# A change to a kernel

A Trainium2 kernel in raw Bass. Each change is traced through the code before it is run; then its result is given, and at the end why.

## The inputs

The reference program's inputs, by name, type and shape:

~~~text
x: float32 [4, 512, 128]
ctx_1024: float32 [4, 32, 128]
mask_Bx1xSxS2_ik1: int32 [4, 1, 512, 32]
g_xattn: float32 [4]
g_ffn: float32 [4]
L0_xattn_Wq: float32 [128, 128]
L0_xattn_bq: float32 [128]
L0_xattn_Wk: float32 [128, 128]
L0_xattn_bk: float32 [128]
L0_xattn_Wv: float32 [128, 128]
L0_xattn_bv: float32 [128]
L0_xattn_Wo: float32 [128, 128]
L0_xattn_bo: float32 [128]
L0_ffn_ln_scale: float32 [128]
L0_ffn_ln_bias: float32 [128]
L0_ffn_gate_w: float32 [8, 128]
L0_ffn_Wg: float32 [8, 128, 256]
L0_ffn_Wu: float32 [8, 128, 256]
L0_ffn_Wd: float32 [8, 256, 128]
L0_ffn_sWg: float32 [128, 256]
L0_ffn_sWu: float32 [128, 256]
L0_ffn_sWd: float32 [256, 128]
L1_xattn_ln1_g: float32 [128]
L1_xattn_ln1_b: float32 [128]
L1_xattn_ln2_g: float32 [128]
L1_xattn_ln2_b: float32 [128]
L1_xattn_Wq: float32 [128, 128]
L1_xattn_Wk: float32 [128, 128]
L1_xattn_Wv: float32 [128, 128]
L1_xattn_Wfc: float32 [128, 128]
L1_ffn_router_w: float32 [128, 8]
L1_ffn_w1: float32 [8, 128, 512]
L1_ffn_w2: float32 [8, 512, 128]
L1_ffn_bias: float32 [1, 1, 128]
L2_xattn_Wv: float32 [8, 8]
L2_xattn_Wk: float32 [8, 8]
L2_xattn_Wq: float32 [8, 8]
L2_xattn_Wout: float32 [128, 128]
L2_xattn_bout: float32 [128]
L2_ffn_router_w: float32 [8, 128]
L2_ffn_expert_bias: float32 [8]
L2_ffn_w1: float32 [8, 256, 128]
L2_ffn_w3: float32 [8, 256, 128]
L2_ffn_w2: float32 [8, 128, 256]
L2_ffn_sw1: float32 [2, 256, 128]
L2_ffn_sw3: float32 [2, 256, 128]
L2_ffn_sw2: float32 [2, 128, 256]
L3_xattn_Wq: float32 [128, 128]
L3_xattn_bq: float32 [128]
L3_xattn_Wv: float32 [128, 128]
L3_xattn_bv: float32 [128]
L3_ffn_Wr: float32 [128, 8]
L3_ffn_W1: float32 [8, 128, 512]
L3_ffn_b1: float32 [8, 512]
L3_ffn_W2: float32 [8, 512, 128]
L3_ffn_b2: float32 [8, 128]
~~~

## The kernel

This version passes the check below. Parts that the changes do not touch are left out, as marked.

~~~python
import concourse.bass as bass
from concourse import mybir
from contextlib import ExitStack
F32 = mybir.dt.float32
BF16 = mybir.dt.bfloat16
I32 = mybir.dt.int32
U32 = mybir.dt.uint32
ALU = mybir.AluOpType
ACT = mybir.ActivationFunctionType
AX = mybir.AxisListType
P = 128
B, S, D, KEYS = 4, 512, 128, 32
TOK = B * S
NTILE = TOK // P
NG = B
GT = S // P
HEADS, HD = 16, 8
HC = P // KEYS
NC = HEADS // HC
VW = HC * HD + HC
E = 8
EPS = 1e-5
LAYERS = 4
TOPK = [2, 2, 2, 1]
WIDE = 512
FC = [2, 4, 2, 4]
CAP = TOK // E
SEG = 2 * E
REGION = TOK + P
ROW = P + 1
NOWHERE = 2 * TOK
TILES = [(k * TOK + E * (P - 1)) // P for k in TOPK]
TILES[1] = SEG * CAP // P
MAXT = max(TILES)
RING = 4
TURN = 2 * RING
HEAD = RING + 2
def flamingo(nc, x_d, ctx_d, mask_d, cols_d, rows_d, attnw_d, small_d, w1_d, w2_d, b1_d, b2_d, out_d):
    ctx = ExitStack()
    with ctx:
        def sb(name, shape, dt=F32):
            return ctx.enter_context(nc.sbuf_tensor(name, shape, dt))
        def sem(name):
            return ctx.enter_context(nc.semaphore(name))
        x = sb("x", [P, NTILE, D])
        ctx_sb = sb("ctx_sb", [P, D])
        ctxn = sb("ctxn", [P, D])
        ctxT = sb("ctxT", [P, P])
        ctxTn = sb("ctxTn", [P, P])
        ctxR = sb("ctxR", [P, 2, B, HC, KEYS])
        cols = sb("cols", [P, 10 + 4 * E])
        rows = sb("rows", [P, 5 * P + 8 + 8])
        attnw = sb("attnw", [P, 11, P])
# ... lines 54 to 77 left out
        stat = sb("stat", [P, 2 * GT, 6])
        mv = sb("mv", [P, 2 * GT, 2])
        rstd = sb("rstd", [P, 2 * GT])
# ... lines 81 to 84 left out
        router0 = sb("router0", [P, E])
# ... lines 86 to 131 left out
        ident = sb("ident", [P, P])
        headmask = sb("headmask", [P, HEADS])
        chunkmask = sb("chunkmask", [P, HC])
        before = sb("before", [P, P], BF16)
# ... lines 136 to 148 left out
        bank = [ctx.enter_context(nc.psum_tensor(f"bank{i}", [P, 512], F32)) for i in range(8)]
        slots = nc.dram_tensor("slots", [E * REGION, ROW], F32, kind="Internal").ap()
        slots1 = nc.dram_tensor("slots1", [SEG * CAP, ROW], F32, kind="Internal").ap()
        result = nc.dram_tensor("result", [2 * TOK, D], F32, kind="Internal").ap()
        C = {n: cols[:, i:i + 1] for i, n in enumerate(
            ["bq0", "bk0", "ln1_g", "ln1_b", "ln2_g", "ln2_b", "ffn_g", "ffn_b", "bq3", "bv3"])}
        router = [cols[:, 10 + E * l:10 + E * (l + 1)] for l in range(LAYERS)]
        R = {n: i * P for i, n in enumerate(["bv0", "bo0", "bo2", "bv3", "ffn1"])}
        ebias = rows[:, 5 * P:5 * P + E]
        gates = rows[:, 5 * P + E:5 * P + E + 8]
        WQ = [attnw[:, 0, :], attnw[:, 4, :], blockw[:, 0, :], attnw[:, 9, :]]
        WK = [attnw[:, 1, :], attnw[:, 5, :], blockw[:, 1, :], attnw[:, 10, :]]
        WV = [attnw[:, 2, :], attnw[:, 6, :], blockw[:, 2, :], attnw[:, 10, :]]
        WO = [attnw[:, 3, :], attnw[:, 7, :], attnw[:, 8, :], None]
        SCALE = [HD ** -0.5, HD ** -0.5, D ** -0.5, 1.0]
        ld_ctx = sem("ld_ctx")
        ld_x = sem("ld_x")
        ld_more_x = sem("ld_more_x")
        ld_small = sem("ld_small")
# ... lines 168 to 186 left out
        Z = {n: sem(n) for n in names}
# ... lines 188 to 193 left out
        def grown(per_layer, l):
            return sum(per_layer[:l])
        PRE = [TILES[0], 0, TILES[2], 0]
        STAGED = [TILES[0], 0, TILES[2], TILES[3]]
        def tile_base(l, counts=TILES):
            return grown(counts, l)
        def ring_base(l, q, n=RING):
            return 16 * sum(len(range(q, TILES[i], n)) for i in range(l))
        def g_at(l, g):
            return l * NG + g
        def n_at(l, n):
            return l * NTILE + n
        PERIOD = [4, 4, 4, 3]
        AT = [dict(combine=-8, stats=-8, scale=-7, tokens=-6, context=-5, queries=-3.5, stats_r=7, scale_r=7,
                   tokens_r=10, logits=10, pick=11, ranks=12, scatter=12,
                   place=13, next_context=18),
              dict(combine=-9, stats=-7.5, scale=-7, tokens=-4, queries=-3, stats_r=7,
                   scale_r=8, tokens_r=10, logits=10, pick=11, ranks=11, scatter=11, place=12, next_context=18),
              dict(combine=-9, stats=-7, scale=-6, tokens=-5, queries=-4, stats_r=7, scale_r=8, tokens_r=9,
                   logits=10, pick=11, ranks=12, scatter=12, place=13, next_context=20),
              dict(combine=-11.5, stats=-11.5, scale=-6, tokens=-5, queries=-5, stats_r=4, scale_r=5, tokens_r=7,
                   logits=8, pick=9, ranks=9, place=10, scatter=11)]
        BANK_R = [(1, 1, 1), (1, 1, 1), (1, 1, 1), (1, 3, 5)]
        GROUPS = range(NG)
        NSH = [1, 0, 2, 0]
        FIRST_PART = [20, 0, 24, 0]
        AHEAD = [2, 0, 2, 0]
        LATE_AT = [[-10] * 5 + [-9], [], [-12] * 4 + [-11] * 3 + [-6, -5, -4], []]
        def parts_of(l, groups):
            parts = []
            for g in groups:
                parts += [(g, i) for i in range(2 * NSH[l])]
                if g > groups[0]:
                    parts.insert(len(parts) - 2 * NSH[l] + 1, (g - 1, 2 * NSH[l]))
            return parts + [(groups[-1], 2 * NSH[l])] if len(groups) else parts
        def shared_parts(l):
            return parts_of(l, range(AHEAD[l])) if NSH[l] else []
        def late_parts(l):
            return parts_of(l, range(AHEAD[l], NG)) if NSH[l] else []
        def shared_slot(l, g):
            return 2 * (g % 2) if NSH[l] == 1 else 0
        def last_step(l):
            return int(max(AT[l]["place"], AT[l]["scatter"] + 3) + 0.5) + PERIOD[l] * (NG - 1)
        def walk(l, tile, pieces, part=None):
            for s in range(int(min(AT[l].values())) - 1, last_step(l) + 1):
                for now in (s - 0.5, s):
                    if now == s:
                        tile(l, s)
                    for distance, groups, piece in pieces:
                        g, rest = divmod(now - distance, PERIOD[l])
                        if rest == 0 and g in groups:
                            piece(l, int(g))
                if part is not None and l and NSH[l - 1]:
                    for at, (g, i) in zip(LATE_AT[l - 1], late_parts(l - 1)):
                        if at == s:
                            part(l - 1, g, i)
                if part is not None and FIRST_PART[l] <= s < FIRST_PART[l] + len(shared_parts(l)):
                    part(l, *shared_parts(l)[s - FIRST_PART[l]])
        def rest_of_parts(l, part, between=None):
            rest = shared_parts(l)[max(0, last_step(l) + 1 - FIRST_PART[l]):]
            for g, i in rest[:1]:
                part(l, g, i)
            if between is not None:
                between(l)
            for g, i in rest[1:]:
                part(l, g, i)
        def numbers(engine, table, start, n, top):
            return nc.values_load_multi_w_load_instructions(
                table[0:1, bass.ds(start, n) if not isinstance(start, int) else slice(start, start + n)],
                engines=[engine], min_val=0, max_val=top,
                skip_runtime_bounds_check_because="the table's entries are clamped when it is made")[1]
        def steps(tiles, step, engine=None):
            e = {}
            for s in range(tiles + 2):
                if s < tiles and engine is not None:
                    e[s] = s // RING if engine[1] == 1 else numbers(engine[0], tab_e, s, 1, E - 1)[0]
                step(s, e)
                e.pop(s - 2, None)
        block = ctx.enter_context(nc.Block())
        @block.sync
        def _(sp):
            x_rows = x_d.rearrange("(t p) d -> p t d", p=P)
            sp.dma_start(ctx_sb[:], ctx_d).then_inc(ld_ctx, 16)
            sp.dma_start(x[:, 0:GT], x_rows[:, 0:GT]).then_inc(ld_x, 16)
            sp.dma_start(cols[:], cols_d).then_inc(ld_small, 16)
            sp.dma_start(attnw[:, 0:4], attnw_d[:, 0:4]).then_inc(ld_small, 16)
            sp.dma_start(rows[:], rows_d.to_broadcast([P, 5 * P + 16])).then_inc(ld_small, 16)
            sp.dma_start(x[:, GT:], x_rows[:, GT:]).then_inc(ld_more_x, 16)
            sp.dma_start(mask_i, mask_d).then_inc(ld_mask, 16)
            sp.dma_start(attnw[:, 4:], attnw_d[:, 4:]).then_inc(ld_attn, 16)
            sp.dma_start(w1[0][:], w1_d[0]).then_inc(ld_w[0], 16)
            sp.dma_start(w2[0][:, 0:(E + 1) * 2], w2_d[0]).then_inc(ld_w[0], 16)
            sp.wait_ge(const, 1)
            sp.dma_start(slots1.rearrange("(t p) d -> p t d", p=P),
                         zeros[:].unsqueeze(1).to_broadcast([P, SEG * CAP // P, ROW])).then_inc(zero_done, 16)
            for h in range(HEADS):
                sp.dma_start(small[h * HD:(h + 1) * HD], small_d).then_inc(ld_heads, 16)
# ... lines 291 to 293 left out
            for l in range(LAYERS):
# ... lines 295 to 306 left out
                def load(s, r):
                    q = s % RING
                    if s >= RING:
                        sp.wait_ge(Z["t_x"], s + (base - RING + 1))
                        sp.wait_ge(Z["t_id"], s + (base - RING + 1))
                    sp.dma_start(xg[:, q, :], src[bass.ds(r, P), :]).then_inc(filled[q], 16)
                def starts(first, n):
                    if l == 1:
                        return [(first + i) * P for i in range(n)]
                    return numbers(mybir.EngineType.SP, tab_r, first, n, E * REGION - P)
# ... lines 317 to 331 left out
                if l == 1:
                    sp.dma_start(b1[:], b1_d).then_inc(ld_w[3], 16)
                    sp.dma_start(b2, b2_d.to_broadcast([P, E * D])).then_inc(ld_w[3], 16)
            for g in range(NG):
                sp.wait_ge(Z["x_done"], g + 1)
# ... lines 337 to 340 left out
        def _(pool):
# ... lines 342 to 383 left out
            def own(instruction):
                selfs[0] += 1
                instruction.then_inc(Z["p_self"], 1)
                pool.wait_ge(Z["p_self"], selfs[0])
            def roots(lo, hi, done, twice=False):
                pool.tensor_scalar(shift[:, lo:hi], mv[:, lo:hi, 0], -1.0, None, ALU.mult)
                if twice:
                    own(pool.tensor_scalar(rstd[:, lo:hi], mv[:, lo:hi, 1], 1 + EPS, EPS * EPS, ALU.mult, ALU.add))
                else:
                    own(pool.tensor_scalar(rstd[:, lo:hi], mv[:, lo:hi, 1], EPS, None, ALU.add))
                own(pool.tensor_tensor(rstd[:, lo:hi], rstd[:, lo:hi], minus_half[:, lo:hi], ALU.pow))
                pool.tensor_tensor(shift[:, lo:hi], shift[:, lo:hi], rstd[:, lo:hi],
                                   ALU.mult).then_inc(done, 1)
            def root(l, g):
                pool.wait_ge(Z["a_stat"], g_at(l, g) + 1)
                if g_at(l, g):
                    pool.wait_ge(Z["a_sc"], g_at(l, g))
                roots(0, GT, Z["a_root"], twice=l == 1)
# ... lines 402 to 414 left out
            def scatter_rows(k, half):
                def scatter(l, g):
                    if k >= TOPK[l]:
                        return
                    pool.wait_ge(Z["r_pos"], g_at(l, g) + 1)
                    if k == 1:
                        pool.wait_ge(Z["r_rows"], g_at(l, g) + 1)
                    if l == 1 and g == 0 and k == half == 0:
                        pool.wait_ge(zero_done, 16)
                    for t in range(g * GT + half * GT // 2, g * GT + (half + 1) * GT // 2):
                        pool.indirect_dma_start(
                            out=(slots1 if l == 1 else slots)[:, :],
                            out_offset=bass.IndirectOffsetOnAxis(ap=pos[:, t, k:k + 1], axis=0),
                            in_=pay[:, k, t, :], in_offset=None,
                            bounds_check=(SEG * CAP if l == 1 else E * REGION) - 1, oob_is_err=False).then_inc(scat[l], 16)
                return scatter
            def context(l, g):
                pool.wait_ge(Z["c_stat"], 1)
                roots(GT, GT + 1, Z["c_root"])
            for l in range(LAYERS):
                at = AT[l]
                walk(l, lambda l, s: None, [
                    (at["stats"], GROUPS, root),
                    (at["context"] if l == 0 else 0, (0,) if l == 0 else (), context),
                    (at["stats_r"], GROUPS, root_routed),
                    *[(at["scatter"] + 2 * k + half, GROUPS, scatter_rows(k, half))
                      for k in range(TOPK[l]) for half in range(2)]])
                base = tile_base(l)
                for s in range(TILES[l]):
                    pool.wait_ge(Z["t_ysb"], s + (base + 1))
# ... lines 445 to 451 left out
        def _(pe):
            pe.wait_ge(const, 2)
            def context(l, g=0):
                src = ctxTn if l == 1 else ctxT
                out = bank[5]
                if l == 0:
                    pe.wait_ge(ld_ctx, 16)
                    pe.transpose(out[:, 0:P], ctx_sb[:], ident[:])
                    pe.wait_ge(Z["c_norm"], 1)
                    pe.transpose(out[:, P:2 * P], ctxn[:], ident[:]).then_inc(Z["c_t"], 1)
                    pe.wait_ge(Z["c_T"], 1)
                    pe.wait_ge(ld_small, 16 * 3)
                    pe.matmul(out[:, 3 * P:3 * P + E], C["ffn_b"].to_broadcast([P, P]), router[0], start=True, stop=True)
                if l == 1:
                    pe.wait_ge(ld_attn, 16)
                if l == 2:
                    pe.wait_ge(blk_done, 1)
                pe.matmul(out[:, 0:P], WK[l], src[:], start=True, stop=True).then_inc(Z["c_k"], 1)
                if l < 3:
                    for b in range(B):
                        keys = ctxR[:, 1 if l == 1 else 0, b].rearrange("p j k -> p (j k)")
                        last = pe.matmul(bank[6][:, b * P:(b + 1) * P], keys, WV[l], start=True, stop=l != 0)
                        if l == 0:
                            last = pe.matmul(bank[6][:, b * P:(b + 1) * P], ones[:],
                                             rows[0:1, R["bv0"]:R["bv0"] + P], start=False, stop=True)
                else:
                    for b in range(B):
                        pe.matmul(bank[6][0:KEYS, b * P:(b + 1) * P], src[:, b * KEYS:(b + 1) * KEYS], WV[l],
                                  start=True, stop=False)
                        last = pe.matmul(bank[6][0:KEYS, b * P:(b + 1) * P], ones[:, 0:KEYS],
                                         rows[0:1, R["bv3"]:R["bv3"] + P], start=False, stop=True)
                last.then_inc(Z["c_v"], 1)
            def next_context(l, g):
                context(l + 1)
            def transpose_tokens(l, g):
                pe.wait_ge(Z["a_sc"], g_at(l, g) + 1)
                for t in range(GT):
                    last = pe.transpose(bank[0][:, t * P:(t + 1) * P], xn[:, t, :], ident[:])
                last.then_inc(Z["a_xt"], 1)
            def queries(l, g):
                pe.wait_ge(Z["a_xT"], g_at(l, g) + 1)
                if l == g == 0:
                    pe.wait_ge(ld_small, 16 * 3)
                pe.matmul(bank[0][:], WQ[l], xT[:], start=True, stop=True).then_inc(Z["a_q"], 1)
            def tile(l, s):
# ... lines 497 to 542 left out
                if 0 <= s - 2 < NTILE:
                    n, N = s - 2, n_at(l, s - 2)
                    pe.wait_ge(Z["a_o"], N + 1)
                    if N >= 1:
                        pe.wait_ge(Z["a_oT"], N)
                    pe.transpose(bank[5][:, 0:P], o[:, n % 2, :], ident[:]).then_inc(Z["a_ot"], 1)
            def scores3(l, g):
                pe.wait_ge(Z["a_qT"], g_at(l, g) + 1)
                pe.wait_ge(Z["a_sub"], n_at(3, g))
                if g == 0:
                    pe.wait_ge(Z["s_x"], 2 * NG)
                for t in range(GT):
                    last = pe.matmul(bank[2][:, t * KEYS:(t + 1) * KEYS], qT[:, g % 2, t * P:(t + 1) * P],
                                     kT[:, g * KEYS:(g + 1) * KEYS], start=True, stop=True)
                last.then_inc(Z["a_s"], 1)
            def transpose3(l, g):
                pe.wait_ge(Z["a_o"], n_at(3, g) + 1)
                pe.wait_ge(Z["a_pT"], n_at(3, g))
                for t in range(GT):
                    last = pe.transpose(bank[4][0:KEYS, t * P:(t + 1) * P], prob[:, 0, t, :], ident[:])
                last.then_inc(Z["a_pt"], 1)
            def values3(l, g):
                pe.wait_ge(Z["a_pT"], n_at(3, g) + 1)
                pe.wait_ge(Z["a_x"], n_at(3, g))
                for t in range(GT):
                    last = pe.matmul(bank[6][:, t * P:(t + 1) * P], probT[0:KEYS, 0, t, :], v3[:, g, :],
                                     start=True, stop=True)
                last.then_inc(Z["a_pr"], 1)
            def transpose_routed(l, g):
                pe.wait_ge(Z["r_sc"], g_at(l, g) + 1)
                if g_at(l, g) and (l < 3 or g == 0):
                    pe.wait_ge(Z["r_pos"], g_at(l, g))
                elif l == 3:
                    pe.wait_ge(Z["r_xT"], g_at(l, g))
                for t in range(GT):
                    last = pe.transpose(bank[1][:, t * P:(t + 1) * P], pay[:, 0, g * GT + t, 0:D], ident[:])
                last.then_inc(Z["r_xt"], 1)
            def logits(l, g):
                pe.wait_ge(Z["r_xT"], g_at(l, g) + 1)
                if l == 3 and g:
                    pe.wait_ge(Z["r_pick"], g_at(l, g))
                src = xfT[:, g * S:(g + 1) * S]
                w = router[l] if l else router0[:]
                for t in range(GT):
                    last = pe.matmul(bank[BANK_R[l][1]][:, t * E:(t + 1) * E], src[:, t * P:(t + 1) * P], w,
                                     start=True, stop=True)
                last.then_inc(Z["r_lg"], 1)
# ... lines 590 to 594 left out
                def add(out, w, counts, n, start=False, stop=False):
                    if l == 1:
                        return pe.matmul(out, w[:], counts.to_broadcast([P, n, 2, E]), start=start, stop=stop)
                    for k in range(TOPK[l]):
                        last = pe.matmul(out, w[:], counts[:, :, k:k + 1, :].to_broadcast([P, n, 2, E]),
                                         start=start and k == 0, stop=stop and k == TOPK[l] - 1)
                    return last
# ... lines 602 to 614 left out
            def spread_tables(l):
                if l == 1:
                    return
                n = TILES[l]
                pe.wait_ge(Z["m_diag"], max(1, l))
                pe.matmul(bank[BANK_R[l][2]][:, 0:3 * n].rearrange("p (i n) -> p i n", i=3), onesb[:],
                          diagonals[:, :, 0:n], start=True, stop=True).then_inc(Z["m_row"], 1)
# ... lines 622 to 648 left out
            def experts(l):
# ... lines 650 to 654 left out
                def transpose_x(k):
                    q = k % RING
                    pe.wait_ge(filled[q], 16 * (k // RING + 1) + ring_base(l, q))
                    pe.transpose(bank[k % 2][:, 0:P], xg[:, q, 0:D], ident[:]).then_inc(Z["t_x"], 1)
                def first(k, e):
                    p = k % 2
                    pe.wait_ge(Z["t_xT"], k + (base + 1))
                    if l != 1:
                        pe.wait_ge(Z["t_w"], k + (sbase + 1))
                    weights = w1f[:, e * WIDE:(e + 1) * WIDE] if l == 1 else wide[:, p]
                    for c in range(WIDE // P):
                        last = pe.matmul(bank[2 + p][:, c * P:(c + 1) * P], weights[:, c * P:(c + 1) * P], xgT[:, p, :],
                                         start=True, stop=True)
                    last.then_inc(Z["t_h"], 1)
                def second(k, e):
                    pe.wait_ge(Z["t_hid"], k + (base + 1))
                    if l == 1 and k == 0:
                        pe.wait_ge(Z["c_blk"], l + 2)
                    if k >= 2:
                        pe.wait_ge(Z["t_ysb"], k + (base - 1))
                    for c in range(nf):
                        last = pe.matmul(bank[6 + k % 2][:, 0:D], hid[:, k % 2, c * P:(c + 1) * P],
                                         w2f[:, bass.ds(e * (nf * D) + c * D, D)], start=c == 0, stop=c == nf - 1)
                    last.then_inc(Z["t_y"], 1)
                n = TILES[l]
                def step(k, e):
                    if k < n:
                        transpose_x(k)
                    if 0 <= k - 1 < n:
                        first(k - 1, e[k - 1])
                    if 0 <= k - 2 < n:
                        second(k - 2, e[k - 2])
                steps(n, step, (mybir.EngineType.PE, l))
            for l in range(LAYERS):
                three = GROUPS if l == 3 else ()
                at = AT[l]
                walk(l, tile, [
                    (at["context"] if l == 0 else 0, (0,) if l == 0 else (), context),
                    (at["next_context"] if l < 3 else 0, (0,) if l < 3 else (), next_context),
                    (at["tokens"], GROUPS, transpose_tokens),
                    (at["queries"], GROUPS, queries),
                    (0, three, scores3), (2, three, transpose3), (3, three, values3),
                    (at["tokens_r"], GROUPS, transpose_routed),
                    (at["logits"], GROUPS, logits),
# ... lines 699 to 704 left out
        def _(act):
            act.wait_ge(const, 1)
            def preload(function):
                act.activation(unused[:], zeros[:, 0:1], function)
                act.drain()
            def context(l, g=0):
                src = bank[5]
                if l == 0:
                    act.wait_ge(ld_small, 16 * 3)
                    act.activation(tg[:], gates, ACT.Tanh).then_inc(tg_done, 1)
                    preload(ACT.Exp)
                    act.wait_ge(Z["c_t"], 1)
                    act.copy(ctxT[:], src[:, 0:P])
                    act.activation(ctxTn[:], src[:, P:2 * P], ACT.Identity, bias=C["ln1_b"],
                                       scale=C["ln1_g"])
                    act.drain()
                    for i, keys in enumerate((ctxT, ctxTn)):
                        for b in range(B):
                            last = act.copy(ctxR[:, i, b], keys[:, b * KEYS:(b + 1) * KEYS].unsqueeze(1)
                                            .to_broadcast([P, HC, KEYS]))
                    last.then_inc(Z["c_T"], 1)
                act.wait_ge(Z["c_k"], l + 1)
                if l in (0, 3):
                    act.activation(kT[:], src[:, 0:P], ACT.Identity,
                                   bias=C["bk0" if l == 0 else "bv3"]).then_inc(Z["c_kT"], 1)
                else:
                    act.copy(kT[:], src[:, 0:P]).then_inc(Z["c_kT"], 1)
            def next_context(l, g):
                context(l + 1)
            def scale(dst, src, lo, done):
                for t in range(GT):
                    last = act.activation(dst(t), src(t), ACT.Identity, bias=shift[:, lo + t:lo + t + 1],
                                          scale=rstd[:, lo + t:lo + t + 1])
                last.then_inc(done, 1)
            def scale_tokens(l, g):
                act.wait_ge(Z["a_root"], g_at(l, g) + 1)
                if g_at(l, g):
                    act.wait_ge(Z["a_xt"], g_at(l, g))
                scale(lambda t: xn[:, t, :], lambda t: x[:, g * GT + t, :], 0, Z["a_sc"])
            def scale_routed(l, g):
                act.wait_ge(Z["r_root"], g_at(l, g) + 1)
                scale(lambda t: pay[:, 0, g * GT + t, 0:D], lambda t: x[:, g * GT + t, :], GT, Z["r_sc"])
            def copy_tokens(l, g):
                act.wait_ge(Z["a_xt"], g_at(l, g) + 1)
                if g_at(l, g):
                    act.wait_ge(Z["a_q"], g_at(l, g))
                if l == 1:
                    act.activation(xT[:], bank[0][:], ACT.Identity, bias=C["ln2_b"], scale=C["ln2_g"]).then_inc(Z["a_xT"], 1)
                else:
                    act.copy(xT[:], bank[0][:]).then_inc(Z["a_xT"], 1)
            def copy_queries(l, g):
                act.wait_ge(Z["a_q"], g_at(l, g) + 1)
                if l in (0, 3):
                    act.activation(qT[:, g % 2], bank[0][:], ACT.Identity,
                                   bias=C["bq0" if l == 0 else "bq3"]).then_inc(Z["a_qT"], 1)
                else:
                    act.copy(qT[:, g % 2], bank[0][:]).then_inc(Z["a_qT"], 1)
            def tile(l, s):
                if l == 3:
                    return
                if 0 <= s - 1 < NTILE:
                    n, N = s - 1, n_at(l, s - 1)
                    act.wait_ge(Z["a_pt"], N + 1)
                    if N >= 2:
                        act.wait_ge(Z["a_pv"], N - 1)
                    act.copy(probT[:, n % 2].rearrange("p c n -> p (c n)"), bank[4][:]).then_inc(Z["a_pT"], 1)
                if 0 <= s < NTILE:
                    act.wait_ge(Z["a_sub"], n_at(l, s) + 1)
                    act.activation(prob[:, s % 2], prob[:, s % 2], ACT.Exp, scale=SCALE[l]).then_inc(Z["a_exp"], 1)
                if 0 <= s - 2 < NTILE:
                    n, N = s - 2, n_at(l, s - 2)
                    act.wait_ge(Z["a_ot"], N + 1)
                    if N >= 2:
                        act.wait_ge(Z["a_pr"], N - 1)
                    act.copy(oT[:, n % 2, :], bank[5][:, 0:P]).then_inc(Z["a_oT"], 1)
            def exp3(l, g):
                act.wait_ge(Z["a_sub"], n_at(3, g) + 1)
                act.activation(prob[:, 0, 0:GT, :], prob[:, 0, 0:GT, :], ACT.Exp).then_inc(Z["a_exp"], 1)
            def copy3(l, g):
                act.wait_ge(Z["a_pt"], n_at(3, g) + 1)
                act.wait_ge(Z["a_pr"], n_at(3, g))
                act.copy(probT[0:KEYS, 0].rearrange("p t n -> p (t n)"), bank[4][0:KEYS, :]).then_inc(Z["a_pT"], 1)
            def copy_routed(l, g):
                act.wait_ge(Z["r_xt"], g_at(l, g) + 1)
                act.copy(xfT[:, g * S:(g + 1) * S], bank[1][:]).then_inc(Z["r_xT"], 1)
                if TOPK[l] == 2:
                    act.wait_ge(Z["r_sc"], g_at(l, g) + 1)
                    act.copy(pay[:, 1, g * GT:(g + 1) * GT, 0:D],
                             pay[:, 0, g * GT:(g + 1) * GT, 0:D]).then_inc(Z["r_rows"], 1)
            def exp_logits(l):
                act.wait_ge(Z["r_top"], l + 1)
                act.activation(ex[:], ex[:], ACT.Exp).then_inc(Z["r_ex"], 1)
            def shared(l, g, i):
                if i < 2 * NSH[l]:
                    n, c = 2 * (NG * grown(NSH, l) + NSH[l] * g) + i, i % 2
                    act.wait_ge(Z["s_h"], n + 1)
                    if n >= 2:
                        act.wait_ge(Z["s_act"], n - 1)
                    act.activation(gat[:, c, :], bank[2 + c][:], ACT.Silu).then_inc(Z["s_gate"], 1)
                elif (g, i) == late_parts(l)[-1]:
                    preload(ACT.Exp)
            def experts(l):
                base = tile_base(l)
                nf = FC[l]
                def copy_x(k):
                    act.wait_ge(Z["t_x"], k + (base + 1))
                    act.copy(xgT[:, k % 2, :], bank[k % 2][:, 0:P]).then_inc(Z["t_xT"], 1)
                def function(k, e):
                    p = k % 2
# ... lines 814 to 822 left out
                    for c in range(nf):
                        last = act.activation(hid[:, p, c * P:(c + 1) * P], bank[2 + p][:, c * P:(c + 1) * P], ACT.Gelu,
                                              bias=b1[:, bass.ds(e * nf + c, 1)])
                    last.then_inc(Z["t_hid"], 1)
                n = TILES[l]
                def step(k, e):
                    if k < n:
                        copy_x(k)
                    if 0 <= k - 1 < n:
                        function(k - 1, e.get(k - 1))
                steps(n, step, (mybir.EngineType.Activation, l) if l == 3 else None)
            for l in range(LAYERS):
                three = GROUPS if l == 3 else ()
                at = AT[l]
                walk(l, tile, [
                    (at["context"] if l == 0 else 0, (0,) if l == 0 else (), context),
                    (at["next_context"] if l < 3 else 0, (0,) if l < 3 else (), next_context),
                    (at["scale"], GROUPS, scale_tokens),
                    (at["tokens"], GROUPS, copy_tokens),
                    (at["queries"], GROUPS, copy_queries),
                    (0, three, exp3), (2, three, copy3),
                    (at["scale_r"], GROUPS, scale_routed),
                    (at["tokens_r"], GROUPS, copy_routed)], shared)
                exp_logits(l)
                if l in (1, 3):
                    preload(ACT.Gelu_apprx_tanh if l == 1 else ACT.Gelu)
                rest_of_parts(l, shared)
                if l == 3:
# ... lines 851 to 856 left out
        def _(dve):
            dve.wait_ge(const, 2)
            def statistics(g, lo, done):
                dve.drain()
                for t in range(GT):
                    dve.bn_stats(stat[:, lo + t, :], x[:, g * GT + t, :])
                dve.drain()
                for t in range(GT):
                    last = dve.bn_aggr(mv[:, lo + t, :], stat[:, lo + t, :])
                last.then_inc(done, 1)
            def stats(l, g):
                if g_at(l, g):
                    dve.wait_ge(Z["a_root"], g_at(l, g))
                if l == 0 and g < 2:
                    dve.wait_ge((ld_x, ld_more_x)[g], 16)
                statistics(g, 0, Z["a_stat"])
            def stats_routed(l, g):
                if g_at(l, g):
                    dve.wait_ge(Z["r_root"], g_at(l, g))
                if l == 0 and g:
                    dve.wait_ge(Z["r_again"], g)
                elif l == 1 and g == 0:
                    dve.wait_ge(Z["r_again"], NG)
                statistics(g, GT, Z["r_stat"])
            def prepare(l, g):
                dve.wait_ge(ld_mask, 16)
                dve.tensor_scalar(maskT[:], mask_i, 0.0, -1e20, ALU.is_equal, ALU.mult)
                dve.wait_ge(tg_done, 1)
                dve.tensor_scalar(brow[:], rows[:, R["ffn1"]:R["ffn1"] + P], tg[:, 5:6], None, ALU.mult)
            def bias_rows(i, name):
                dve.drain()
                dve.tensor_scalar(bo_left[:, 0], rows[:, R[name]:R[name] + P], 1.0 / KEYS, None, ALU.mult)
                dve.drain()
                for c in range(HC - 1):
                    dve.tensor_copy(bo_parts[:, c], bo_left[:, c])
                    dve.drain()
                    if c + 1 < HC - 1:
                        dve.tensor_tensor(bo_left[:, c + 1], bo_left[:, c], bo_parts[:, c], ALU.subtract)
                    if c == 0:
                        last = dve.tensor_scalar(bo_rows[:, i], bo_parts[:, 0], chunkmask[:, 0:1], None, ALU.mult)
                    else:
                        last = dve.scalar_tensor_tensor(bo_rows[:, i], bo_parts[:, c], chunkmask[:, c:c + 1], bo_rows[:, i],
                                                        ALU.mult, ALU.add)
                    if c + 1 < HC - 1:
                        dve.drain()
                last.then_inc(Z["bo_rows"], 1)
            def context(l, g=0):
                if l == 0:
                    dve.wait_ge(ld_ctx, 16)
                    dve.bn_stats(stat[:, GT, :], ctx_sb[:])
                    dve.drain()
                    dve.bn_aggr(mv[:, GT, :], stat[:, GT, :]).then_inc(Z["c_stat"], 1)
                    dve.wait_ge(Z["c_root"], 1)
                    dve.tensor_scalar(ctxn[:], ctx_sb[:], mv[:, GT, 0:1], rstd[:, GT:GT + 1], ALU.subtract,
                                      ALU.mult).then_inc(Z["c_norm"], 1)
                    dve.tensor_copy(vblk[:, :, :, HC * HD:VW].rearrange("p b c j -> p (b c) j"),
                                    chunkmask[:].unsqueeze(1).to_broadcast([P, B * NC, HC]))
                    dve.wait_ge(ld_small, 16 * 3)
                    dve.tensor_scalar(router0[:], router[0], C["ffn_g"], None, ALU.mult)
                    bias_rows(0, "bo0")
                    bias_rows(1, "bo2")
                if l == 2:
                    dve.wait_ge(ld_heads, 16 * HEADS)
                    for i in range(3):
                        last = dve.tensor_tensor(blockw[:, i, :].rearrange("p (h e) -> p h e", h=HEADS),
                                                 small[:, i, :].unsqueeze(1).to_broadcast([P, HEADS, HD]),
                                                 headmask[:].unsqueeze(2).to_broadcast([P, HEADS, HD]), ALU.mult)
                    last.then_inc(blk_done, 1)
                if l < 3:
                    dve.wait_ge(Z["c_kT"], l + 1)
                    if l == 0:
                        dve.tensor_copy(router0_b[:], bank[5][:, 3 * P:3 * P + E])
                    for b in range(B):
                        dve.tensor_tensor(kblk[:, b],
                                          kT[:, b * KEYS:(b + 1) * KEYS].unsqueeze(1).to_broadcast([P, HEADS, KEYS]),
                                          headmask[:].unsqueeze(2).to_broadcast([P, HEADS, KEYS]), ALU.mult)
                    dve.wait_ge(Z["c_v"], l + 1)
                    for b in range(B):
                        last = dve.tensor_tensor(
                            vblk[:, b, :, 0:HC * HD].rearrange("p c (j d) -> p c j d", j=HC),
                            bank[6][:, b * P:(b + 1) * P].rearrange("p (c j d) -> p c j d", c=NC, j=HC),
                            chunkmask[:].unsqueeze(1).unsqueeze(3).to_broadcast([P, NC, HC, HD]), ALU.mult)
                    last.then_inc(Z["c_blk"], 1)
                else:
                    dve.wait_ge(Z["c_kT"], l + 1)
                    dve.wait_ge(Z["c_v"], l + 1)
                    dve.tensor_copy(v3[:].rearrange("p b d -> p (b d)"), bank[6][0:KEYS, :]).then_inc(Z["c_blk"], 1)
            def next_context(l, g):
                context(l + 1)
            def tile(l, s):
# ... lines 947 to 958 left out
                if soft:
                    N = n_at(l, s)
# ... lines 961 to 965 left out
                if norm:
                    if M >= 2:
                        dve.wait_ge(Z["a_ot"], M - 1)
                    dve.tensor_tensor(o[:, p, :].rearrange("p (c j d) -> p c j d", c=NC, j=HC),
                                      pv[:, :, 0:HC * HD].rearrange("p c (j d) -> p c j d", j=HC),
                                      rinv[:, p, :].rearrange("p (c j) -> p c j", c=NC).unsqueeze(3)
                                      .to_broadcast([P, NC, HC, HD]), ALU.mult).then_inc(Z["a_o"], 1)
                if soft:
                    if N >= 2:
                        dve.wait_ge(Z["a_pt"], N - 1)
                    dve.tensor_tensor(prob[:, s % 2], sc, mx[:, s % 2, :].unsqueeze(2).to_broadcast([P, HEADS, KEYS]),
                                      ALU.subtract).then_inc(Z["a_sub"], 1)
            def soft3(l, g):
                dve.wait_ge(Z["a_s"], n_at(3, g) + 1)
                dve.wait_ge(Z["a_pt"], n_at(3, g))
                sc = bank[2][:, 0:GT * KEYS].rearrange("p (t k) -> p t k", t=GT)
                dve.tensor_reduce(mx[:, 0, 0:GT], sc, AX.X, ALU.max)
                dve.drain()
                dve.tensor_tensor(prob[:, 0, 0:GT, :], sc, mx[:, 0, 0:GT].unsqueeze(2).to_broadcast([P, GT, KEYS]),
                                  ALU.subtract).then_inc(Z["a_sub"], 1)
            def norm3(l, g):
                dve.wait_ge(Z["a_exp"], n_at(3, g) + 1)
                dve.tensor_reduce(rinv[:, 0, 0:GT], prob[:, 0, 0:GT, :], AX.X, ALU.add)
                dve.drain()
                dve.reciprocal(rinv[:, 1, 0:GT], rinv[:, 0, 0:GT])
                dve.drain()
                dve.tensor_tensor(prob[:, 0, 0:GT, :], prob[:, 0, 0:GT, :],
                                  rinv[:, 1, 0:GT].unsqueeze(2).to_broadcast([P, GT, KEYS]),
                                  ALU.mult).then_inc(Z["a_o"], 1)
            def into_x3(l, g):
                dve.wait_ge(Z["a_pr"], n_at(3, g) + 1)
                xs = x[:, g * GT:(g + 1) * GT].rearrange("p t d -> p (t d)")
                dve.scalar_tensor_tensor(xs, bank[6][:], tg[:, 3:4], xs, ALU.mult, ALU.add).then_inc(Z["a_x"], 1)
# ... lines 999 to 1060 left out
            def tables(l):
                dve.tensor_tensor(ex[:], top[:], top[:, :, 0:1].to_broadcast([P, NTILE, 8]),
                                  ALU.subtract).then_inc(Z["r_top"], 1)
                if l == 1:
                    dve.tensor_copy(count[:], bank[1][:, GT * SEG:(GT + 1) * SEG])
# ... lines 1066 to 1138 left out
            def experts(l):
# ... lines 1140 to 1143 left out
                def ids(k):
                    q, i = k % RING, k % TURN
                    dve.wait_ge(filled[q], 16 * (k // RING + 1) + ring_base(l, q))
                    dve.scalar_tensor_tensor(row[:, i:i + 1], xg[:, q, D:D + 1], valid[:, k:k + 1],
                                             away[:, k:k + 1], ALU.mult, ALU.add).then_inc(Z["t_id"], 1)
                def stage(k, e):
                    if k >= 2 and l == 3:
                        dve.wait_ge(Z["t_h"], k + (base - 1))
                    dve.tensor_scalar(wide[:, k % 2, :], w1f[:, bass.ds(e * WIDE, WIDE)], 1.0, None,
                                      ALU.mult).then_inc(Z["t_w"], 1)
                def gate_up(k):
                    p = k % 2
                    dve.wait_ge(Z["t_pre"], k + (pbase + 1))
                    dve.tensor_tensor(hid[:, p, 0:256], pre[:, p, 0:256], bank[2 + p][:, 256:512], ALU.mult).then_inc(Z["t_hid"], 1)
                def copy_y(k, e):
                    p, q = k % 2, k % RING
                    dve.wait_ge(Z["t_y"], k + (base + 1))
                    if k >= RING:
                        dve.wait_ge(put[q], 16 * (k // RING) + ring_base(l, q))
                    if l == 3:
                        dve.tensor_tensor(ysb[:, q, :], bank[6 + p][:, 0:D], b2[:, bass.ds(e * D, D)], ALU.add).then_inc(Z["t_ysb"], 1)
                    else:
                        dve.tensor_copy(ysb[:, q, :], bank[6 + p][:, 0:D]).then_inc(Z["t_ysb"], 1)
                def step(k, e):
                    if k < n:
                        if l != 1:
                            stage(k, e[k])
                        ids(k)
                    if l in (0, 2) and 0 <= k - 1 < n:
                        gate_up(k - 1)
                    if 0 <= k - 2 < n:
                        copy_y(k - 2, e.get(k - 2))
                steps(n, step, (mybir.EngineType.DVE, l) if l != 1 else None)
                weights(l)
            def combine(l, g):
                dve.wait_ge(back[g], 16 * sum(TOPK[:l + 1]))
                dve.drain()
# ... lines 1181 to 1191 left out
            def combine_last(l, g):
                combine(l - 1, g)
            for l in range(LAYERS):
                three = GROUPS if l == 3 else ()
                at = AT[l]
                walk(l, tile, [
                    (0, three, soft3), (1, three, norm3), (4, three, into_x3),
                    (at["combine"], GROUPS if l else (), combine_last),
                    (at["stats"], GROUPS, stats),
                    (at["context"] if l == 0 else 0, (0,) if l == 0 else (), context),
                    (at["next_context"] if l < 3 else 0, (0,) if l < 3 else (), next_context),
                    (1, (0,) if l == 0 else (), prepare),
                    (at["stats_r"], GROUPS, stats_routed),
                    (at["pick"], GROUPS, pick),
                    (at["place"], GROUPS, place_rows)], shared)
                if l == 3:
                    dve.wait_ge(ld_w[3], 16 * 4)
                tables(l)
                rest_of_parts(l, shared)
                experts(l)
            for g in range(NG):
                combine(LAYERS - 1, g)
def kernel(**inputs):
    import numpy as np
# ... lines 1216 to 1219 left out
    def columns(*names):
        return [a[n].reshape(P, 1) for n in names]
    def wide(*parts):
        return c(np.concatenate(parts, axis=2).transpose(1, 0, 2))
    def tall(w):
        e, f, d = w.shape
        return c(w.reshape(e, f // P, P, d).transpose(2, 0, 1, 3).reshape(P, e * (f // P), d))
    def stack(*ws):
        return np.concatenate([w if w.ndim == 3 else w[None] for w in ws], axis=0)
# ... lines 1229 to 1233 left out
    attnw = c(np.stack([a["L0_xattn_Wq"].T, a["L0_xattn_Wk"].T, a["L0_xattn_Wv"].T, a["L0_xattn_Wo"].T,
                        a["L1_xattn_Wq"], a["L1_xattn_Wk"], a["L1_xattn_Wv"], a["L1_xattn_Wfc"],
                        a["L2_xattn_Wout"].T, a["L3_xattn_Wq"], a["L3_xattn_Wv"]], axis=1))
    small = c(np.stack([a["L2_xattn_Wq"].T, a["L2_xattn_Wk"].T, a["L2_xattn_Wv"].T], axis=1))
    T = lambda w: w.transpose(0, 2, 1)
# ... lines 1239 to 1249 left out
    h = {n: nc.dram_tensor(f"in_{n}", v.shape, mybir.dt.from_np(v.dtype), kind="ExternalInput").ap()
         for n, v in arrays.items()}
    out = nc.dram_tensor("out_0", (TOK, D), F32, kind="ExternalOutput").ap()
# ... lines 1253 to 1257 left out
~~~

## The check

Each version is built for the chip and then run in the instruction-level simulator with its race detector on. The run must end, and the outputs must be finite and agree with the reference within bounds. A version can fail by a data race, a semaphore race, a deadlock, NaN or inf, wrong values, a read of memory that it has not written, or a refusal by the build. The simulator fills memory that was never written with NaN and refuses most reads of bytes that still belong to an earlier tile.

## Change 1, to the kernel above

~~~diff
--- before.py
+++ after.py
@@ -204,7 +204,8 @@
         def n_at(l, n):
             return l * NTILE + n
         PERIOD = [4, 4, 4, 3]
-        AT = [dict(combine=-8, stats=-8, scale=-7, tokens=-6, context=-5, queries=-3.5, stats_r=7, scale_r=7,
+        AT = [dict(combine=-8, stats=-8, scale=-5, tokens=-3, context_T=-8, context=-7, queries=-2,
+                   context_stat=1, context_root=2, context_norm=3, context_nT=5, stats_r=7, scale_r=7,
                    tokens_r=10, logits=10, pick=11, ranks=12, scatter=12,
                    place=13, next_context=18),
               dict(combine=-9, stats=-7.5, scale=-7, tokens=-4, queries=-3, stats_r=7,
@@ -273,10 +274,10 @@
         @block.sync
         def _(sp):
             x_rows = x_d.rearrange("(t p) d -> p t d", p=P)
+            sp.dma_start(x[:, 0:GT], x_rows[:, 0:GT]).then_inc(ld_x, 16)
             sp.dma_start(ctx_sb[:], ctx_d).then_inc(ld_ctx, 16)
-            sp.dma_start(x[:, 0:GT], x_rows[:, 0:GT]).then_inc(ld_x, 16)
+            sp.dma_start(attnw[:, 0:4], attnw_d[:, 0:4]).then_inc(ld_small, 16)
             sp.dma_start(cols[:], cols_d).then_inc(ld_small, 16)
-            sp.dma_start(attnw[:, 0:4], attnw_d[:, 0:4]).then_inc(ld_small, 16)
             sp.dma_start(rows[:], rows_d.to_broadcast([P, 5 * P + 16])).then_inc(ld_small, 16)
             sp.dma_start(x[:, GT:], x_rows[:, GT:]).then_inc(ld_more_x, 16)
             sp.dma_start(mask_i, mask_d).then_inc(ld_mask, 16)
@@ -435,7 +436,7 @@
                 at = AT[l]
                 walk(l, lambda l, s: None, [
                     (at["stats"], GROUPS, root),
-                    (at["context"] if l == 0 else 0, (0,) if l == 0 else (), context),
+                    *([(at["context_root"], (0,), context)] if l == 0 else []),
                     (at["stats_r"], GROUPS, root_routed),
                     *[(at["scatter"] + 2 * k + half, GROUPS, scatter_rows(k, half))
                       for k in range(TOPK[l]) for half in range(2)]])
@@ -455,10 +456,6 @@
                 src = ctxTn if l == 1 else ctxT
                 out = bank[5]
                 if l == 0:
-                    pe.wait_ge(ld_ctx, 16)
-                    pe.transpose(out[:, 0:P], ctx_sb[:], ident[:])
-                    pe.wait_ge(Z["c_norm"], 1)
-                    pe.transpose(out[:, P:2 * P], ctxn[:], ident[:]).then_inc(Z["c_t"], 1)
                     pe.wait_ge(Z["c_T"], 1)
                     pe.wait_ge(ld_small, 16 * 3)
                     pe.matmul(out[:, 3 * P:3 * P + E], C["ffn_b"].to_broadcast([P, P]), router[0], start=True, stop=True)
@@ -481,7 +478,14 @@
                         last = pe.matmul(bank[6][0:KEYS, b * P:(b + 1) * P], ones[:, 0:KEYS],
                                          rows[0:1, R["bv3"]:R["bv3"] + P], start=False, stop=True)
                 last.then_inc(Z["c_v"], 1)
+            def context_T(l, g):
+                pe.wait_ge(ld_ctx, 16)
+                pe.transpose(bank[5][:, 0:P], ctx_sb[:], ident[:]).then_inc(Z["c_t"], 1)
+            def context_nT(l, g):
+                pe.wait_ge(Z["c_norm"], 1)
+                pe.transpose(bank[5][:, P:2 * P], ctxn[:], ident[:]).then_inc(Z["c_t"], 1)
             def next_context(l, g):
+                pe.wait_ge(Z["c_T"], 2)
                 context(l + 1)
             def transpose_tokens(l, g):
                 pe.wait_ge(Z["a_sc"], g_at(l, g) + 1)
@@ -689,7 +693,8 @@
                 three = GROUPS if l == 3 else ()
                 at = AT[l]
                 walk(l, tile, [
-                    (at["context"] if l == 0 else 0, (0,) if l == 0 else (), context),
+                    *([(at["context_T"], (0,), context_T), (at["context"], (0,), context),
+                       (at["context_nT"], (0,), context_nT)] if l == 0 else []),
                     (at["next_context"] if l < 3 else 0, (0,) if l < 3 else (), next_context),
                     (at["tokens"], GROUPS, transpose_tokens),
                     (at["queries"], GROUPS, queries),
@@ -712,23 +717,27 @@
                 if l == 0:
                     act.wait_ge(ld_small, 16 * 3)
                     act.activation(tg[:], gates, ACT.Tanh).then_inc(tg_done, 1)
-                    preload(ACT.Exp)
-                    act.wait_ge(Z["c_t"], 1)
-                    act.copy(ctxT[:], src[:, 0:P])
-                    act.activation(ctxTn[:], src[:, P:2 * P], ACT.Identity, bias=C["ln1_b"],
-                                       scale=C["ln1_g"])
-                    act.drain()
-                    for i, keys in enumerate((ctxT, ctxTn)):
-                        for b in range(B):
-                            last = act.copy(ctxR[:, i, b], keys[:, b * KEYS:(b + 1) * KEYS].unsqueeze(1)
-                                            .to_broadcast([P, HC, KEYS]))
-                    last.then_inc(Z["c_T"], 1)
                 act.wait_ge(Z["c_k"], l + 1)
                 if l in (0, 3):
                     act.activation(kT[:], src[:, 0:P], ACT.Identity,
                                    bias=C["bk0" if l == 0 else "bv3"]).then_inc(Z["c_kT"], 1)
                 else:
                     act.copy(kT[:], src[:, 0:P]).then_inc(Z["c_kT"], 1)
+            def repeat_keys(i, keys):
+                act.drain()
+                for b in range(B):
+                    last = act.copy(ctxR[:, i, b], keys[:, b * KEYS:(b + 1) * KEYS].unsqueeze(1)
+                                    .to_broadcast([P, HC, KEYS]))
+                last.then_inc(Z["c_T"], 1)
+            def context_T(l, g):
+                preload(ACT.Exp)
+                act.wait_ge(Z["c_t"], 1)
+                act.copy(ctxT[:], bank[5][:, 0:P])
+                repeat_keys(0, ctxT)
+            def context_nT(l, g):
+                act.wait_ge(Z["c_t"], 2)
+                act.activation(ctxTn[:], bank[5][:, P:2 * P], ACT.Identity, bias=C["ln1_b"], scale=C["ln1_g"])
+                repeat_keys(1, ctxTn)
             def next_context(l, g):
                 context(l + 1)
             def scale(dst, src, lo, done):
@@ -835,7 +844,8 @@
                 three = GROUPS if l == 3 else ()
                 at = AT[l]
                 walk(l, tile, [
-                    (at["context"] if l == 0 else 0, (0,) if l == 0 else (), context),
+                    *([(at["context_T"], (0,), context_T), (at["context"], (0,), context),
+                       (at["context_nT"], (0,), context_nT)] if l == 0 else []),
                     (at["next_context"] if l < 3 else 0, (0,) if l < 3 else (), next_context),
                     (at["scale"], GROUPS, scale_tokens),
                     (at["tokens"], GROUPS, copy_tokens),
@@ -900,21 +910,24 @@
                     if c + 1 < HC - 1:
                         dve.drain()
                 last.then_inc(Z["bo_rows"], 1)
+            def context_stat(l, g):
+                dve.wait_ge(ld_ctx, 16)
+                dve.bn_stats(stat[:, GT, :], ctx_sb[:])
+                dve.drain()
+                dve.bn_aggr(mv[:, GT, :], stat[:, GT, :]).then_inc(Z["c_stat"], 1)
+                dve.wait_ge(ld_small, 16 * 3)
+                dve.tensor_scalar(router0[:], router[0], C["ffn_g"], None, ALU.mult)
+                bias_rows(0, "bo0")
+            def context_norm(l, g):
+                dve.wait_ge(Z["c_root"], 1)
+                dve.tensor_scalar(ctxn[:], ctx_sb[:], mv[:, GT, 0:1], rstd[:, GT:GT + 1], ALU.subtract,
+                                  ALU.mult).then_inc(Z["c_norm"], 1)
+            def more_bias(l, g):
+                bias_rows(1, "bo2")
             def context(l, g=0):
                 if l == 0:
-                    dve.wait_ge(ld_ctx, 16)
-                    dve.bn_stats(stat[:, GT, :], ctx_sb[:])
-                    dve.drain()
-                    dve.bn_aggr(mv[:, GT, :], stat[:, GT, :]).then_inc(Z["c_stat"], 1)
-                    dve.wait_ge(Z["c_root"], 1)
-                    dve.tensor_scalar(ctxn[:], ctx_sb[:], mv[:, GT, 0:1], rstd[:, GT:GT + 1], ALU.subtract,
-                                      ALU.mult).then_inc(Z["c_norm"], 1)
                     dve.tensor_copy(vblk[:, :, :, HC * HD:VW].rearrange("p b c j -> p (b c) j"),
                                     chunkmask[:].unsqueeze(1).to_broadcast([P, B * NC, HC]))
-                    dve.wait_ge(ld_small, 16 * 3)
-                    dve.tensor_scalar(router0[:], router[0], C["ffn_g"], None, ALU.mult)
-                    bias_rows(0, "bo0")
-                    bias_rows(1, "bo2")
                 if l == 2:
                     dve.wait_ge(ld_heads, 16 * HEADS)
                     for i in range(3):
@@ -1198,9 +1211,9 @@
                     (0, three, soft3), (1, three, norm3), (4, three, into_x3),
                     (at["combine"], GROUPS if l else (), combine_last),
                     (at["stats"], GROUPS, stats),
-                    (at["context"] if l == 0 else 0, (0,) if l == 0 else (), context),
+                    *([(at["context"], (0,), context), (at["context_stat"], (0,), context_stat),
+                       (at["context_norm"], (0,), context_norm), (4, (0,), prepare), (6, (0,), more_bias)] if l == 0 else []),
                     (at["next_context"] if l < 3 else 0, (0,) if l < 3 else (), next_context),
-                    (1, (0,) if l == 0 else (), prepare),
                     (at["stats_r"], GROUPS, stats_routed),
                     (at["pick"], GROUPS, pick),
                     (at["place"], GROUPS, place_rows)], shared)
~~~

### Trace

1. The diff, hunk by hunk.
- AT[0]: scale -7→-5, tokens -6→-3, queries -3.5→-2, context -5→-7. New keys are context_T=-8, context_stat=1, context_root=2, context_norm=3 and context_nT=5.
- SP: x[:, 0:GT] is loaded before ctx_sb, and attnw before cols.
- Pool: `context` runs at context_root.
- PE: both context transposes leave `context` for `context_T` (bank5 columns 0:P) and `context_nT` (bank5 columns P:2P). Each increments c_t. `next_context` waits c_T >= 2.
- ACT: the ctxT, ctxTn and ctxR copies move to `context_T` and `context_nT`. Each increments c_T through `repeat_keys`.
- DVE: statistics, router0 and bias row 0 move to step 1, the norm to step 3, `prepare` from 1 to 4, and bias row 1 to step 6.

2. Walk range. `int(min(AT[l].values())) - 1` is -9 for layer 0, so -8 is visited. `last_step` uses only place and scatter, giving 15 + 12 = 27 for layer 0. `divmod(5 - 5, 4)` gives g = 0, so `context_nT` runs once. At 9, g = 1 is outside (0,). In every whole step `tile` is issued before the pieces.

3. SP loads. ld_small still gets three DMAs, and every printed wait asks for the full 48. ld_ctx and ld_x each have one DMA and a wait at 16. The reordering changes no count.

4. The start of the chain.
- PE at -8 waits ld_ctx, transposes into bank5, c_t=1.
- ACT at -8 waits c_t 1, copies ctxT, drains, writes ctxR[0], c_T=1.
- PE at -7 waits c_T 1 and ld_small 48, then writes bank5[:, 3P:3P+E] and bank5[:, 0:P] (c_k=1), and bank6 (c_v=1). ACT's read of bank5 is over by then.
- ACT at -7 runs Tanh and waits c_k 1. It copies kT, c_kT=1.
- DVE at -7 waits c_kT 1, copies router0_b, and makes kblk and vblk.
No cycle here.

5. Could the later scale/tokens/queries deadlock?
- Pool root g0 (-8) needs a_stat 1 from DVE -8.
- ACT scale g0 (-5) needs a_root 1. PE tokens (-3) needs a_sc 1, ACT tokens a_xt 1, PE queries (-2) a_xT 1, ACT queries a_q 1.
- Root g1 (-4) waits a_sc 1. ACT scale g1 (-1) waits a_root 2 and a_xt 1.
- Root g2 (0) waits a_sc 2, and root g3 (4) waits a_sc 3, which ACT gives at step 3.
All producers sit earlier. bank0: PE tokens g1 (step 1) waits a_sc 2, issued by ACT at -1 after its bank0 query copy at -2. ACT is strict FIFO, so that read precedes the write.

6. Context normalisation. DVE step 1: `bn_aggr(...).then_inc(Z["c_stat"], 1)`. Pool step 2 waits c_stat 1, with root g2 already passed. DVE step 3 waits c_root 1, then c_norm=1. Does `stats_routed` overwrite mv[:, GT] too early? It runs on DVE at step 7, after c_root was waited on and after a drain. Pool's routed roots are in a partly omitted function, but their statistics come from that later point. Closed. PE step 5 waits c_norm 1 and ACT step 5 waits c_t 2, so there is no cycle among the printed waits.

7. Moved waits and readers.
- Waits for ld_ctx stay on PE and DVE. DVE's wait for ld_small is now in `context_stat` (step 1), before `prepare` reads rows at 4.
- router0 is written at step 1. `logits` at 10 waits r_xT, which descends from DVE's stats_routed at 7.
- ctxR[1] and ctxTn are read by PE in layer 1's context, at step 18, behind `pe.wait_ge(Z["c_T"], 2)`.
- tg: Tanh is before the kT activation on ACT's FIFO, and DVE waited for c_kT, so a DVE tile using tg before step 4 is still behind it.
- maskT, brow and the wait values for bo_rows have readers in omitted lines of `tile` and others. Whether one is needed before step 4 or 6 is not shown.

8. bank5 at step 5. Between the old first and second transposes nobody read the bank, and both preceded every tile. Now PE issues, at step 5:
- in `tile(0, 5)`, s-2=3: waits `Z["a_o"]` 4 and `Z["a_oT"]` 3, then `pe.transpose(bank[5][:, 0:P], o[:, n % 2, :], ident[:]).then_inc(Z["a_ot"], 1)`, giving a_ot=4. These are the final lines of tile;
- then `pe.wait_ge(Z["c_norm"], 1)` and `pe.transpose(bank[5][:, P:2 * P], ctxn[:], ident[:])`.
ACT in its tile(0, 5) waits a_ot 4 and runs `act.copy(oT[:, n % 2, :], bank[5][:, 0:P])`, giving a_oT=4.
Does anything place that copy before or after PE's second transpose? PE waits only for c_norm, set by DVE at step 3. The a_oT wait was for 3, the copy of n=2. The copy itself waits for a_ot 4, which fires before the second transpose. So the two are unordered. They touch different columns of the same bank, on all four quadrants.

9. Does the difference in columns save it? The Trainium skill's PSUM page states that a TensorE write and a ScalarE read in one bank and quadrant collide even at disjoint columns, that the hardware does not arbitrate, and that guarding must be by bank × quadrant. The timing is close too: a_ot=4 releases the ACT copy just as PE goes on to the next transpose, whose c_norm was met about two steps earlier. Nothing closes this one.

10. Other direction: ACT `context_nT` reads bank5[:, P:2P] after the n=3 copy set a_oT=4. PE tile(0, 6) transposes n=4 into bank5 on a_oT 4 and a_o 5. Neither says the context read is over. An omitted wait for a_pT earlier in PE's tile could order it, so this one stays open. The conflict of step 8 does not depend on it.

11. next_context at step 18: the last o transpose is n=15 at step 17. c_T 2 comes from ACT step 5. Ordering with the last oT copy rests on omitted lines of tile that this diff does not change.

12. Weighing. Semaphore counts for c_t and c_T are consistent, no deadlock appears in the printed waits, and the data values are the same. The fault met first is at layer 0, step 5: PE's write of bank5[:, P:2P] beside ACT's read of bank5[:, 0:P], with no ordering semaphore. By bytes they are disjoint, so a pass remains possible if conflicts were judged by bytes alone. The check names data races, and the bank is the unit the memory requires. The forecast is a PSUM bank conflict, reported as a data race.

Verdict before the run: it fails with a data race (chance of passing: 36 in 100).

### Result

The version failed with a data race.

~~~text
PsumBankConflict: PSUM bank conflict (core 0): Activation READ(bank5) and the earlier PE WRITE(bank5) both use PSUM bank 5, partitions 0-31, and nothing orders them: the earlier instruction is PE instruction #79 and engine Activation is only synchronized with PE instructions through #78.
Prior Instruction I-3009 :  PE Matmult wait:S[c_norm]>=1 out=[dt.float32@bank5_set+128:[[512, 128], [1, 128]]] in=[dt.float32@ident_set:[[128, 128], [1, 128]], dt.float32@ctxn_set:[[128, 128], [1, 128]]] start_tensor_calc=True stop_tensor_calc=True is_transpose=True tile_size=(128, 128) tile_position=(0, 0)  update:S[c_t]++1
Current Instruction I-8289 : ACT TensorCopy wait:S[a_pr]>=2 out=[dt.float32@oT_set+128:[[256, 128], [1, 128]]] in=[dt.float32@bank5_set:[[512, 128], [1, 128]]]  update:S[a_oT]++1
~~~

## Trying a fix

Steps 8 and 9 found it: I-3009, PE #79, is the c_norm transpose; I-8289 is the n=3 oT copy, synchronized only through #78. PE needs a_oT 4 before writing. Step 10's reverse conflict also needs closing: c_T 2 must precede PE's next bank5 write.

~~~diff
--- before.py
+++ after.py
@@ -483,6 +483,8 @@
                 pe.transpose(bank[5][:, 0:P], ctx_sb[:], ident[:]).then_inc(Z["c_t"], 1)
             def context_nT(l, g):
+                pe.wait_ge(Z["a_oT"], AT[0]["context_nT"] - 1)
                 pe.wait_ge(Z["c_norm"], 1)
                 pe.transpose(bank[5][:, P:2 * P], ctxn[:], ident[:]).then_inc(Z["c_t"], 1)
+                pe.wait_ge(Z["c_T"], 2)
             def next_context(l, g):
                 pe.wait_ge(Z["c_T"], 2)
~~~

The first wait is for 5 - 1 = 4, the copy of n=3; the second holds PE until ACT has read columns P:2P. Both bank5 directions are then ordered. ACT issues context_nT directly after tile(0, 5) and before copy_tokens, as PE does, so no printed wait forms a cycle. The remaining risk is that the omitted parts of tile make ACT's or DVE's step 5 depend on later PE work, or that moved bias rows hide another fault. Chance of passing: 84 in 100.

The patched version passed the check.

The pass confirms that, in the simulator, the two waits together order the printed conflict and bring no deadlock; the patched version was not run on a chip. They cure the fault but order more than needed: c_T 2 also covers the `ctxR` copies and holds PE before `transpose_tokens` at step 5, where a wait before `tile(0, 6)` writes bank 5 would do. No run tested that wait alone; "also needs closing" guesses at left-out lines.

## Why change 1 failed

The deciding rule is in the Trainium skill's PSUM page and in the message: two engines may not use one bank and quadrant with nothing ordering them, even at disjoint columns. In the original kernel both context transposes ran at -5, before any tile, and `pe.wait_ge(Z["c_T"], 1)` held PE until ACT had read them. By that page a run on the chip can go wrong too, with an error and wrong data, when the two overlap (not run).

The trace in hindsight. The forecast was right. Step 8 decided it; it left out the copy's further wait for a_pr 2, which orders nothing after the second context transpose. Step 9 supplied the bank rule, and the result settles step 12's doubt whether conflicts are judged by bytes alone. Step 9's nearness in time was a guess. Steps 7, 10 and 11 rested partly on omitted lines of `tile`. The runs leave open whether step 10's second suspicion was a fault; the patched version closes it, since PE waits for c_T 2 before it writes bank 5 again.

To carry over. When a PSUM access is moved, list every other engine's access to the same bank and quadrants around its new place and find what orders each; disjoint columns give no protection.
